# A change to a kernel

A Trainium2 kernel in raw Bass. Each change is traced through the code before it is run; then its result is given, and at the end why.

## The inputs

The reference program's inputs, by name, type and shape:

~~~text
x: float32 [8192, 128]
adj: int32 [8192, 8192]
L0_gnn_W: float32 [128, 128]
L0_gnn_a: float32 [256, 1]
L1_gnn_W: float32 [128, 128]
L1_gnn_a: float32 [64, 1]
L1_gnn_gamma: float32 [128]
L1_gnn_beta: float32 [128]
L2_gnn_W: float32 [128, 128]
L2_gnn_b: float32 [128]
L3_gnn_W_w: float32 [128, 128]
L3_gnn_W_b: float32 [128]
L3_gnn_a: float32 [256, 1]
~~~

## The kernel

This version passes the check below. Parts that the changes do not touch are left out, as marked.

~~~python
# ... lines 1 to 6 stand in the diff
I32 = mybir.dt.int32
U8 = mybir.dt.uint8
U16 = mybir.dt.uint16
ALU = mybir.AluOpType
ACT = mybir.ActivationFunctionType
AX = mybir.AxisListType
RMAX = bass.bass_isa.ReduceOp.max
P = 128
BW = 2048
BANK = 512
SLOTS = 4
QR = 4
CAP = 80.0
EPS = 1e-5
CODE_SCALE = 40.0
CODE_BIAS = 0.4054651 - CODE_SCALE
BIT_GT0 = 5
# ... lines 24 to 41 stand in the diff
    NT = N // P
    NB = N // BW
    BT = BW // P
    NQ = NT // SLOTS
    TURNS = NQ // QR
    BK = BW // BANK
    NG = -(-BT // GT)
    with ExitStack() as ctx:
        def sb(name, shape, dt):
            return ctx.enter_context(nc.sbuf_tensor(name, shape, dt))
        def sem(name):
            return ctx.enter_context(nc.semaphore(name))
        code_dram = nc.dram_tensor("code_dram", [NB * NT, P, BW], U8, kind="Internal").ap()
# ... lines 55 to 63 stand in the diff
        code_f8 = code[:, :, :].bitcast(F8)
        quads = adj_sb[:, :, :].rearrange("p s w -> p (s w)")
        quad_u8 = quads.bitcast(U8).rearrange("p (c s w) -> p c s w", c=QR, s=SLOTS)
        mask_u16 = prob[:, :, :].rearrange("p s w -> p (s w)").bitcast(U16).rearrange(
            "p (m s h w) -> p m s h w", m=MR, s=SLOTS, h=2)
        mask = prob[:, :, :].rearrange("p s w -> p (s w)").bitcast(F16).rearrange(
            "p (m s w) -> p m s w", m=MR, s=SLOTS)
        quad_u16 = quads.bitcast(U16).rearrange("p (c s w) -> p c s w", c=QR, s=SLOTS)
        sums_t = sb("sums_t", [P, BW], F32)
        res = sb("res", [P, BT, D], F32)
# ... lines 74 to 80 stand in the diff
        inv_n = sb("inv_n", [P, P], F32)
# ... lines 82 to 91 left out
        b3_col = sb("b3_col", [P, 1], F32)
# ... lines 93 to 118 stand in the diff
        x_loaded = sem("x_loaded")
        x_t_in = [sem(f"x_t_in{n}") for n in range(4)]
# ... lines 121 to 126 stand in the diff
        s0_ready = sem("s0_ready")
        s0_used = sem("s0_used")
# ... lines 129 to 134 stand in the diff
        def of(layer, name):
            key = f"l{layer}_{name}"
            if key not in named:
                named[key] = sem(key)
            return named[key]
        LAYERS = (0, 1, 2, 3)
# ... lines 141 to 180 stand in the diff
            for dst, src in ((w_raw[:, 0, :], w0), (w_tr[0], w0_t), (w_raw[:, 1, :], w1), (w_raw[:, 2, :], w2_t),
# ... lines 182 to 191 left out
            for k in range(SLOTS):
                sp.dma_start(adj_sb[:, k, :], adj[k]).then_inc(adj_in[k], 16)
            with sp.Fori(1, NB * NQ) as q:
                for k in range(SLOTS):
# ... lines 196 to 209 stand in the diff
                            sp.wait_ge(of(layer, "prob_ready"), (turn - 1) * (QR * SLOTS) + (c + 1) * SLOTS)
                        else:
                            sp.wait_ge(of(layer, "mask_ready"), (turn - 1) * QR + (c + 1))
# ... lines 213 to 229 left out
        def _(act):
            def exps(layer):
                al = ATTENTION[layer]
# ... lines 233 to 253 stand in the diff
                nc.scalar.activation(xs[:, k, 1:D], src[:, j, 1:D], ACT.Identity, scale=v_nat[:, j],
                                     bias=v_mean[:, j]).then_inc(of(layer, "xs_ready"), 1)
                nc.scalar.copy(xs[:, k, 0:1], v_nat[:, j]).then_inc(of(layer, "xs_ready"), 1)
            def take_sums(layer, ib):
# ... lines 258 to 264 stand in the diff
            def pieces(layer, ib):
# ... lines 266 to 286 left out
                def put_result():
# ... lines 288 to 292 left out
                    nc.scalar.copy(x_cur[:, bass.ds(ib * BT, BT), :], res[:, :, :]).then_inc(of(layer, "x_stored"), 1)
                    for g in range(BK):
# ... lines 295 to 300 stand in the diff
                    late[f"deviations_{n}a"] = lambda n=n: deviations(n, upper)
# ... lines 302 to 309 stand in the diff
                for k in range(SLOTS):
                    step = ib * NT + q * SLOTS + k
                    j = bass.ds(q * SLOTS + k, 1)
                    if layer == 0:
                        act.wait_ge(adj_in[k], (ib * NQ + q) * 16 + 16)
                        act.wait_ge(code_stored[k], (ib * NQ + q) * 16 + 16)
                    stationary(layer, j, k, step + 1)
                    if layer == 0:
                        nc.scalar.activation(code_f8[:, k, :].rearrange("p (a h) -> p h a", h=2),
                                             adj_sb[:, k, :].rearrange("p (h a) -> p h a", h=2), ACT.Exp,
                                             scale=CODE_SCALE, bias=code_bias[:, 0:1], saturate=False)\
                            .then_inc(adj_coded, 1)
# ... lines 322 to 327 stand in the diff
                        take_sums(layer, ib - 1)
                    late[k]()
# ... lines 330 to 356 stand in the diff
                        piece()
            act.wait_ge(out_stored, 16 * NB + 16)
        @block.vector
        def _(dve):
            count = [0]
            def link(ins):
                count[0] += 1
                ins.then_inc(dve_chain, 1)
                dve.wait_ge(dve_chain, count[0])
            def prepare_weights():
# ... lines 367 to 380 left out
                link(nc.vector.tensor_scalar(proj[1][:, 0:D], epi[0][:, 0:D], 1.0 / SPLIT, None, ALU.mult))
                link(nc.vector.tensor_scalar(proj[2][:, 0:D], epi[0][:, D:2 * D], 1.0 / SPLIT, None, ALU.mult))
# ... lines 383 to 392 stand in the diff
                    nc.vector.tensor_copy(s_nat[:, ib * BT:(ib + 1) * BT, :], SNAT).then_inc(s0_used, 1)
            def add_h(n):
                if n == 0:
                    dve.wait_ge(x_loaded, 16)
                dve.wait_ge(h_ready, n + 1)
                nc.vector.tensor_tensor(x_cur[:, 4 * n:4 * n + 4, :], epi[n % EB][:, :].rearrange("p (t d) -> p t d", d=D),
                                        x_in[:, 4 * n:4 * n + 4, :], ALU.add).then_inc(h_used, 1)
            def sum_x(ib):
                nc.vector.tensor_reduce(x_part[:, ib, :], x_in[:, ib * BT:(ib + 1) * BT, :].rearrange("p t d -> p d t"),
                                        AX.X, ALU.add).then_inc(of(0, "sum_ready"), 1)
            def mean_copy(layer):
# ... lines 404 to 408 left out
                if layer == 3:
                    ins = nc.vector.tensor_tensor(mean_b[:, :], MEAN, b3_b[:, :], ALU.add)
                else:
# ... lines 412 to 451 stand in the diff
                norms = LAYER_NORMS[layer]
# ... lines 453 to 458 left out
                def residual(groups):
# ... lines 460 to 478 left out
                    for g in groups:
                        for t in range(g * GT, min(g * GT + GT, BT)):
# ... lines 481 to 484 left out
                            else:
                                ins = nc.vector.scalar_tensor_tensor(
# ... lines 487 to 499 stand in the diff
                def scales(n):
                    dve.wait_ge(of(layer, "std_ready"), ib * norms + (n + 1))
                    tie(nc.vector.reciprocal(stat[:, 3, :], stat[:, 2, :]))
                    nc.vector.tensor_tensor(stat[:, 4, :], stat[:, 3, :], stat[:, 0, :], ALU.mult)\
                        .then_inc(of(layer, "scales_ready"), 1)
# ... lines 505 to 511 left out
                def finish():
                    if layer + 1 in MEAN_ROWS:
                        dve.wait_ge(of(layer, "x_stored"), ib + 2)
# ... lines 515 to 533 stand in the diff
                for pair in range(0, SLOTS, 2):
# ... lines 535 to 540 stand in the diff
                    for k in range(pair, pair + 2):
# ... lines 542 to 547 left out
            def codes_in(layer, ib, turn, c):
                dve.wait_ge(of(layer, f"code_in{c}"), (ib * TURNS + turn) * 16 + 16)
# ... lines 550 to 564 stand in the diff
                nc.vector.tensor_scalar(quad_u16[:, c, :, :], quad_u16[:, c, :, :], 0x101 << BIT_GT0, None,
                                        ALU.bitwise_and).then_inc(of(3, "mask_ready"), 1)
                dve.wait_ge(of(3, "mask_ready"), ib * NQ + q + 1)
                for k in range(SLOTS):
                    dve.wait_ge(of(3, "t_ready"), ib * NT + q * SLOTS + (k + 1))
                    halves = prob[:, k, :].rearrange("p (h a) -> p h a", h=2)
                    nc.vector.scalar_tensor_tensor(halves, halves, 1.0,
# ... lines 572 to 582 stand in the diff
                if layer == 3:
                    dve.sem_inc(out_stored, 16)
                else:
                    dve.sem_inc(of(layer, "x_stored"), 1)
# ... lines 587 to 607 stand in the diff
        @block.tensor
        def _(pe):
            def prepare_weights():
# ... lines 611 to 614 left out
                nc.tensor.matmul(epi[1][:, 0:2], w_tr[0], a_cols[:, 0:2], start=True, stop=True)
                nc.tensor.matmul(epi[1][:, 2:4], w_tr[1], a_cols[:, 2:4], start=True, stop=True)
# ... lines 617 to 625 stand in the diff
                        mm = nc.tensor.matmul(SNAT[:, t, :], x_t_sb[ib][:, t * P:(t + 1) * P], sv0[:, :],
                                              start=True, stop=True)
                    mm.then_inc(s0_ready, 1)
# ... lines 629 to 636 stand in the diff
                                          w_raw[:, 0, :], start=True, stop=True)
                mm.then_inc(h_ready, 1)
# ... lines 639 to 650 stand in the diff
                mm.then_inc(of(layer, "col_ready"), 1)
# ... lines 652 to 675 stand in the diff
                            k = t - g * GT
                            mm = nc.tensor.matmul(epi[g % EB][:, k * (D + 1):(k + 1) * (D + 1)],
                                                  sums_t[:, t * P:(t + 1) * P], proj[layer][:, :], start=True, stop=True)
                        mm.then_inc(of(layer, "proj_ready"), 1)
                def next_s():
                    pe.wait_ge(of(layer, "normed"), ib + 1)
                    for g in range(BK):
                        if g >= EB:
                            pe.wait_ge(of(layer, "tr_copied"), ib * BK + (g - EB + 1))
                        for k in range(4):
# ... lines 686 to 696 stand in the diff
                q = turn * QR + c
                first, last = is_at(turn, 0) and c == 0, is_at(turn, TURNS - 1) and c == QR - 1
# ... lines 699 to 702 left out
                for k in range(SLOTS):
# ... lines 704 to 708 left out
                    for h in range(1 if layer in ATTENTION else 2):
                        for b in range(BK):
                            if start and h == 0:
                                pe.wait_ge(of(layer, "sums_ready"), ib * BK + (b + 1))
                            if layer in ATTENTION:
# ... lines 714 to 729 stand in the diff
            for n in range(BK):
# ... lines 731 to 751 stand in the diff
                if layer >= 2:
                    for piece in pieces(layer, NB - 1).values():
# ... lines 754 to 766 left out
def kernel(**inputs):
# ... lines 768 to 774 left out
    for name, lay in _LAYOUT.items():
        a = _np.ascontiguousarray(lay(inputs))
        arrays[f"in_{name}"] = a
        args.append(nc.dram_tensor(f"in_{name}", a.shape, _mybir.dt.from_np(a.dtype), kind="ExternalInput").ap())
# ... lines 779 to 782 left out
~~~

## The check

Each version is built for the chip and then run in the instruction-level simulator with its race detector on. The run must end, and the outputs must be finite and agree with the reference within bounds. A version can fail by a data race, a semaphore race, a deadlock, NaN or inf, wrong values, a read of memory that it has not written, or a refusal by the build. The simulator fills memory that was never written with NaN and refuses most reads of bytes that still belong to an earlier tile.

## Change 1, to the kernel above

~~~diff
--- before.py
+++ after.py
@@ -1,6 +1,7 @@
 import concourse.bass as bass
 from concourse import mybir
 from contextlib import ExitStack
+from math import exp
 F32 = mybir.dt.float32
 F16 = mybir.dt.float16
 F8 = mybir.dt.float8e5
@@ -24,18 +25,20 @@
 BIT_EQ1 = 1
 BIT_2_M7 = 13
 MR = 2
-POS = 16
 PLACES = {
-    "attention": {"project_1": 0, "project_2": 3, "residual_1": 4, "residual_2": 7, "means_0": 8,
-                  "deviations_0a": 9, "deviations_0b": 10, "scales_0": 12, "normalize_0a": 13, "normalize_0b": 14,
-                  "put": 15, "next_s": 15, "finish": 15},
-    "mask": {"project_1": 0, "project_2": 3, "residual_1": 4, "residual_2": 7, "means_0": 7,
-             "deviations_0a": 8, "deviations_0b": 8, "scales_0": 10, "normalize_0a": 11, "normalize_0b": 11,
-             "own_norm": 12, "means_1": 12, "deviations_1a": 13, "deviations_1b": 13, "scales_1": 15,
-             "normalize_1a": 15, "normalize_1b": 15, "put": 12, "next_s": 12, "finish": 15},
+    "attention": {"project_1": 0, "project_2": 3, "project_3": 6, "residual_1": 4, "residual_2": 7,
+                  "residual_3": 10, "mean_rows": 13, "means_0": 16, "deviations_0a": 17, "deviations_0b": 18,
+                  "scales_0": 21, "normalize_0a": 22, "normalize_0b": 23, "put": 27, "finish": 27, "split": 29},
+    "mask": {"project_1": 0, "project_2": 2, "project_3": 4, "residual_1": 4, "residual_2": 6,
+             "residual_3": 8, "mean_rows": 9, "means_0": 10, "deviations_0a": 11, "deviations_0b": 11,
+             "scales_0": 13, "normalize_0a": 14, "normalize_0b": 14, "own_norm": 16, "means_1": 17,
+             "deviations_1a": 17, "deviations_1b": 17, "scales_1": 20, "normalize_1a": 21,
+             "normalize_1b": 21, "put": 15, "next_s": 14, "finish": 23, "split": 23},
 }
+PLACES_OF_TURN = {"attention": QR * SLOTS, "mask": QR * SLOTS // 2}
 GT = 3
 EB = 3
+PROJECTIONS = 3
 SPLIT = 4096.0
 def graph_layers(nc, x, x_t, adj, w0, w0_t, a0, w1, gamma, beta, w2_t, b2, w3, w3_t, a3, b3, out):
     N, D = x.shape
@@ -55,9 +58,9 @@
         code_quads = code_dram.rearrange("(n s) p w -> n p s w", s=SLOTS)
         x_in = sb("x_in", [P, NT, D], F32)
         x_cur = sb("x_cur", [P, NT, D], F32)
-        shared = sb("shared", [P, NT * D], F32)
-        w_row = shared[:, :]
-        parts = shared[:, :].bitcast(F16).rearrange("p (h t d) -> p h t d", h=2, t=NT)
+        w_row = sb("w_row", [P, N], F32)
+        parts = {layer: ap.bitcast(F16).rearrange("p (b h t d) -> p b h t d", b=NB, h=2, t=BT)
+                 for layer, ap in ((1, w_row[:, :]), (2, x_in[:, :, :].rearrange("p t d -> p (t d)")))}
         adj_sb = sb("adj_sb", [P, SLOTS, BW], I32)
         prob = sb("prob", [P, SLOTS, BW], F32)
         code = sb("code", [P, SLOTS, BW], U8)
@@ -74,7 +77,7 @@
         sq = sb("sq", [P, BW], F32)
         sq3 = sq[:, :].rearrange("p (t d) -> p t d", d=D)
         x_t_sb = [prob[:, 3, :], res[:, :, :].rearrange("p t d -> p (t d)"), sq[:, :], sums_t[:, :]]
-        diag = [prob[:, n, 0:BANK] for n in range(2)]
+        s1_wide = {layer: sb(f"s1_wide{layer}", [P, P], F32) for layer in (0, 3)}
         xs = sb("xs", [P, SLOTS, D], F32)
         ident = sb("ident", [P, P], F32)
         ones = sb("ones", [P, P], F32)
@@ -93,26 +96,25 @@
         b2_row = sb("b2_row", [1, D], F32)
         b3_wide = prob[:, 2, 2 * D:3 * D]
         b3_b = sb("b3_b", [P, D], F32)
-        sv0 = sb("sv0", [P, 3], F32)
-        sv3 = sb("sv3", [P, 2], F32)
-        c3 = sb("c3", [P, 2], F32)
-        s_nat = sb("s_nat", [P, NT, 3], F32)
+        sv0 = sb("sv0", [P, 2], F32)
+        sv3 = sb("sv3", [P, 1], F32)
+        c3 = sb("c3", [P, 1], F32)
+        s_nat = sb("s_nat", [P, NT, 2], F32)
         x_part = sb("x_part", [P, NB, D], F32)
         mean_b = sb("mean_b", [P, D], F32)
         t_wide = fold_t[:, :]
         s_max = sb("s_max", [P, 2], F32)
-        w_log = sb("w_log", [P, NT], F32)
-        s2_rel = sb("s2_rel", [P, NT], F32)
-        w_nat = sb("w_nat", [P, NT], F32)
+        w_bias = sb("w_bias", [P, 1], F32)
         r_nat = sb("r_nat", [P, NT], F32)
         v_nat = sb("v_nat", [P, NT], F32)
         v_mean = sb("v_mean", [P, NT], F32)
         den = sb("den", [P, 4, BT], F32)
+        s2_rel = den[:, :, :].rearrange("p a t -> p (a t)")
         stat = sb("stat", [P, 5, BT], F32)
         acc = ctx.enter_context(nc.psum_tensor("acc", [P, BK, BANK], F32))
         epi = [ctx.enter_context(nc.psum_tensor(f"epi{n}", [P, BANK], F32)) for n in range(EB)]
         small = ctx.enter_context(nc.psum_tensor("small", [P, BANK], F32))
-        SNAT = small[:, 16:16 + 3 * BT].rearrange("p (t c) -> p t c", c=3)
+        SNAT = small[:, 16:16 + 2 * BT].rearrange("p (t c) -> p t c", c=2)
         MEAN = small[:, 128:256]
         COL = small[:, 256:257]
         weights_in = sem("weights_in")
@@ -121,6 +123,7 @@
         consts_ready = sem("consts_ready")
         fold_ready = sem("fold_ready")
         fold_products = sem("fold_products")
+        s1_wide_ready = sem("s1_wide_ready")
         weights_ready = sem("weights_ready")
         h_ready = sem("h_ready")
         h_used = sem("h_used")
@@ -129,6 +132,7 @@
         dve_chain = sem("dve_chain")
         adj_in = [sem(f"adj_in{k}") for k in range(SLOTS)]
         adj_coded = sem("adj_coded")
+        quad_used = sem("quad_used")
         code_stored = [sem(f"code_stored{k}") for k in range(SLOTS)]
         out_stored = sem("out_stored")
         named = {}
@@ -141,40 +145,44 @@
         ATTENTION = {0: 0.01, 3: 0.2}
         MEAN_ROWS = (0, 1, 3)
         LAYER_NORMS = {0: 1, 1: 2, 2: 1, 3: 1}
-        S_NEXT = {2: 2}
         def is_at(index, n):
             return isinstance(index, int) and index == n
         def kind(layer):
             return "attention" if layer in ATTENTION else "mask"
+        def nothing():
+            pass
+        NOTHING = [nothing] * (QR * SLOTS)
+        def at_places(layer, items):
+            per_turn = PLACES_OF_TURN[kind(layer)]
+            late = [[] for _ in range(max([place for place, _ in items] + [0]) // per_turn * per_turn + per_turn)]
+            for place, piece in items:
+                late[place].append(piece)
+            return [(lambda those=those: [piece() for piece in those]) for those in late]
+        def placed(layer, pieces):
+            return at_places(layer, [(PLACES[kind(layer)][name], piece) for name, piece in pieces.items()])
         def blocks(eng, layer, quad, first_late, after_first, pieces, peel_last=False):
-            straight = 1 if layer in ATTENTION else 2
-            per_quad = POS // (straight * QR)
+            per_turn = PLACES_OF_TURN[kind(layer)]
+            per_quad = per_turn // QR
+            def turn_of(ib, turn, late):
+                for c in range(QR):
+                    quad(ib, turn, c, late[c * per_quad:(c + 1) * per_quad])
             def one(ib, late):
-                for n in range(straight * QR):
-                    quad(ib, n // QR, n % QR, late[n * per_quad:(n + 1) * per_quad])
-                turn_ends = TURNS - 1 if peel_last else TURNS
+                straight = len(late) // per_turn
+                for turn in range(straight):
+                    turn_of(ib, turn, late[turn * per_turn:(turn + 1) * per_turn])
+                turn_ends = max(TURNS - 1 if peel_last else TURNS, straight)
                 if turn_ends - straight > 1:
                     with eng.Fori(straight, turn_ends) as turn:
-                        for c in range(QR):
-                            quad(ib, turn, c, NOTHING)
-                else:
-                    for c in range(QR):
-                        quad(ib, straight, c, NOTHING)
-                if peel_last:
-                    for c in range(QR):
-                        quad(ib, TURNS - 1, c, NOTHING)
+                        turn_of(ib, turn, NOTHING)
+                else:
+                    for turn in range(straight, turn_ends):
+                        turn_of(ib, turn, NOTHING)
+                for turn in range(turn_ends, TURNS):
+                    turn_of(ib, turn, NOTHING)
             one(0, first_late)
             after_first()
             with eng.Fori(1, NB) as ib:
                 one(ib, placed(layer, pieces(ib - 1)))
-        def nothing():
-            pass
-        NOTHING = [nothing] * POS
-        def placed(layer, pieces):
-            late = [[] for _ in range(POS)]
-            for name, piece in pieces.items():
-                late[PLACES[kind(layer)][name]].append(piece)
-            return [lambda those=those: [piece() for piece in those] for those in late]
         block = ctx.enter_context(nc.Block())
         @block.sync
         def _(sp):
@@ -196,14 +204,20 @@
                     sp.wait_ge(of(0, "prob_ready"), (q - 1) * SLOTS + (k + 1))
                     sp.wait_ge(adj_coded, (q - 1) * SLOTS + (k + 1))
                     sp.dma_start(adj_sb[:, k, :], adj[q * SLOTS + k]).then_inc(adj_in[k], 16)
-            for k in range(SLOTS):
-                sp.wait_ge(code_stored[k], 16 * NB * NQ + 16)
-            sp.wait_ge(of(0, "prob_ready"), NB * NT)
             for layer in (1, 2, 3):
-                if layer > 1:
-                    sp.wait_ge(of(layer - 1, "mask_ready"), NB * NQ)
                 for c in range(QR):
+                    if layer == 1:
+                        sp.wait_ge(of(0, "prob_ready"), NB * NT - SLOTS + (c + 1))
+                        sp.wait_ge(adj_coded, NB * NT - SLOTS + (c + 1))
+                        if c == 0:
+                            for k in range(SLOTS):
+                                sp.wait_ge(code_stored[k], 16 * NB * NQ)
+                    else:
+                        sp.wait_ge(of(layer - 1, "mask_ready"), NB * NQ - QR + (c + 1))
                     sp.dma_start(quad_u8[:, c, :, :], code_quads[c]).then_inc(of(layer, f"code_in{c}"), 16)
+                if layer == 1:
+                    for k in range(SLOTS):
+                        sp.wait_ge(code_stored[k], 16 * NB * NQ + 16)
                 with sp.Fori(1, NB * TURNS) as turn:
                     for c in range(QR):
                         if layer in ATTENTION:
@@ -233,21 +247,20 @@
                 act.wait_ge(of(layer, "logs_ready"), 1)
                 if layer:
                     act.wait_ge(of(layer - 1, "x_stored"), NB + 1)
-                nc.scalar.activation(w_nat[:, :], w_log[:, :], ACT.Exp).then_inc(of(layer, "exps_ready"), 1)
-                nc.scalar.activation(r_nat[:, :], s2_rel[:, :], ACT.Exp, scale=1.0 - al)\
+                nc.scalar.activation(r_nat[:, :], s2_rel, ACT.Exp, scale=1.0 - al)\
                     .then_inc(of(layer, "exps_ready"), 1)
-                nc.scalar.activation(v_nat[:, :], s2_rel[:, :], ACT.Exp, scale=al)\
+                nc.scalar.activation(v_nat[:, :], s2_rel, ACT.Exp, scale=al)\
                     .then_inc(of(layer, "exps_ready"), 1)
-            def row_copies(layer):
-                with act.Fori(0, NT // 8) as g:
-                    for n in range(2):
-                        act.wait_ge(of(layer, "row_ready"), g * 2 + (n + 1))
-                        nc.scalar.copy(w_row[:, bass.ds((g * 2 + n) * BANK, BANK)], epi[n][:, :])\
-                            .then_inc(of(layer, "row_copied"), 1)
-            def split_hi(layer, ib, stored):
-                act.wait_ge(of(layer - 1, "x_stored"), stored)
-                nc.scalar.activation(parts[:, 0, ib * BT:(ib + 1) * BT, 1:D], x_cur[:, ib * BT:(ib + 1) * BT, 1:D],
-                                     ACT.Copy, scale=SPLIT).then_inc(of(layer, "hi_ready"), 1)
+            def first_rows(g):
+                act.wait_ge(of(0, "row_ready"), g + 1)
+                src = acc[:, g, :] if g < BK else small[:, :]
+                nc.scalar.activation(w_row[:, g * BANK:(g + 1) * BANK], src, ACT.Exp, scale=1.0 - ATTENTION[0],
+                                     bias=w_bias[:, 0:1]).then_inc(of(0, "row_exps"), 1)
+            def last_rows(ib):
+                if ib == 0:
+                    act.wait_ge(of(3, "s1_copied"), NB * BK + EB)
+                nc.scalar.activation(w_row[:, ib * BW:(ib + 1) * BW], w_row[:, ib * BW:(ib + 1) * BW], ACT.Exp,
+                                     scale=1.0 - ATTENTION[3], bias=w_bias[:, 0:1]).then_inc(of(3, "row_exps"), BK)
             def stationary(layer, j, k, count):
                 act.wait_ge(of(layer, "prob_used"), count)
                 src = x_in if layer == 0 else x_cur
@@ -258,7 +271,7 @@
                 if layer in ATTENTION:
                     act.wait_ge(of(layer, "prob_used"), ib * NT + (NT + SLOTS))
                 else:
-                    act.wait_ge(of(layer, "quad_used"), ib * NQ + (NQ + MR))
+                    act.wait_ge(quad_used, ((layer - 1) * NB + ib) * NQ + (NQ + MR))
                 for b in range(BK):
                     nc.scalar.copy(sums_t[:, b * BANK:(b + 1) * BANK], acc[:, b, :])\
                         .then_inc(of(layer, "sums_ready"), 1)
@@ -295,6 +308,15 @@
                         act.wait_ge(of(layer, "tr_ready"), ib * BK + (g + 1))
                         nc.scalar.copy(sq[:, g * BANK:(g + 1) * BANK], epi[g % EB][:, :])\
                             .then_inc(of(layer, "tr_copied"), 1)
+                    for g in range(BK):
+                        act.wait_ge(of(3, "s1_ready"), ib * BK + (g + 1))
+                        nc.scalar.copy(w_row[:, bass.ds(ib * BW + g * BANK, BANK)], epi[g % EB][:, :])\
+                            .then_inc(of(3, "s1_copied"), 1)
+                def split():
+                    act.wait_ge(of(layer, "x_stored"), ib + 2)
+                    nc.scalar.activation(parts[layer + 1][:, bass.ds(ib, 1), 0, :, 1:D].rearrange("p b t d -> p (b t) d"),
+                                         x_cur[:, bass.ds(ib * BT, BT), 1:D],
+                                         ACT.Copy, scale=SPLIT).then_inc(of(layer + 1, "hi_ready"), 1)
                 upper, lower = range(BT // 2), range(BT // 2, BT)
                 late = {}
                 for n in range(norms):
@@ -302,8 +324,7 @@
                     late[f"deviations_{n}b"] = lambda n=n: deviations(n, lower)
                     late[f"normalize_{n}a"] = lambda n=n: normalize(n, upper)
                     late[f"normalize_{n}b"] = lambda n=n: normalize(n, lower)
-                if layer > 1:
-                    late["put"] = put_result
+                late.update({"put": put_result} if layer > 1 else {"split": split})
                 return late
             def attention_quad(layer, ib, turn, c, late):
                 q = turn * QR + c
@@ -322,6 +343,10 @@
                         act.wait_ge(adj_coded, step + 1)
                         act.dma_start(code_dram[step], code[:, k, :]).then_inc(code_stored[k], 16)
                     else:
+                        if k == 0 and c == 0 and is_at(turn, 0) and is_at(ib, 0):
+                            act.wait_ge(of(3, "row_capped"), 1)
+                        elif k == 0 and c == 0 and is_at(turn, 0):
+                            act.wait_ge(of(3, "row_capped"), ib + 1)
                         nc.scalar.activation(prob[:, k, :], w_row[:, bass.ds(ib * BW, BW)], ACT.Relu,
                                              scale=r_nat[:, j], bias=minus_1[:, 0:1]).then_inc(of(3, "t_ready"), 1)
                     if k == 1 and c == 0 and is_at(turn, 0) and not is_at(ib, 0):
@@ -330,27 +355,28 @@
             def mask_quad(layer, ib, turn, c, late):
                 if c == 0 and is_at(turn, 0) and not is_at(ib, 0):
                     take_sums(layer, ib - 1)
-                if late is not NOTHING:
-                    late[0]()
-                    late[1]()
+                late[0]()
+                late[1]()
             act.wait_ge(consts_ready, 7)
             for k in range(SLOTS):
                 act.sem_inc(code_stored[k], 16)
             for layer in LAYERS:
                 if layer in ATTENTION:
                     exps(layer)
-                    row_copies(layer)
+                    if layer == 0:
+                        for g in range(BK):
+                            first_rows(g)
+                        late = at_places(0, [(g + 1, lambda g=g: first_rows(g)) for g in range(BK, NB * BK)])
+                    else:
+                        last_rows(0)
+                        late = at_places(3, [(4 * ib - 2, lambda ib=ib: last_rows(ib)) for ib in range(1, NB)])
                     act.wait_ge(of(layer, "bias_ready"), 1)
-                    blocks(act, layer, lambda ib, turn, c, late: attention_quad(layer, ib, turn, c, late), NOTHING, nothing,
+                    blocks(act, layer, lambda ib, turn, c, late: attention_quad(layer, ib, turn, c, late), late, nothing,
                            lambda ib: pieces(layer, ib))
                 else:
                     take_sums(layer - 1, NB - 1)
-                    for ib in range(NB - 1):
-                        split_hi(layer, ib, NB)
-                    late = placed(layer, pieces(layer - 1, NB - 1))
-                    late[POS - 1] = lambda last=late[POS - 1]: (last(), split_hi(layer, NB - 1, NB + 1))
-                    blocks(act, layer, lambda ib, turn, c, late: mask_quad(layer, ib, turn, c, late), late, nothing,
-                           lambda ib: pieces(layer, ib))
+                    blocks(act, layer, lambda ib, turn, c, late: mask_quad(layer, ib, turn, c, late),
+                           placed(layer, pieces(layer - 1, NB - 1)), nothing, lambda ib: pieces(layer, ib))
                 if layer >= 2:
                     take_sums(layer, NB - 1)
                     for piece in pieces(layer, NB - 1).values():
@@ -383,10 +409,14 @@
                 link(nc.vector.tensor_copy(proj[3][:, 0:D], epi[0][:, 2 * D:3 * D]))
                 link(nc.vector.tensor_copy(proj[2][0:1, 0:D], b2_row[:, :]))
                 link(nc.vector.tensor_copy(proj[3][0:1, 0:D], b3_b[0:1, :]))
-                link(nc.vector.memset(sv0[:, 2:3], 1.0 / D))
-                link(nc.vector.tensor_copy(sv0[:, 0:2], epi[1][:, 0:2]))
-                link(nc.vector.tensor_copy(sv3[:, :], epi[1][:, 2:4]))
-                nc.vector.tensor_copy(c3[:, :], epi[1][:, 4:6]).then_inc(weights_ready, 1)
+                nc.vector.tensor_scalar(s1_wide[0][:, :], ones[:, :], epi[1][:, 0:1], None, ALU.mult)\
+                    .then_inc(s1_wide_ready, 1)
+                link(nc.vector.memset(sv0[:, 1:2], 1.0 / D))
+                link(nc.vector.tensor_copy(sv0[:, 0:1], epi[1][:, 1:2]))
+                link(nc.vector.tensor_copy(sv3[:, :], epi[1][:, 3:4]))
+                nc.vector.tensor_scalar(s1_wide[3][:, :], ones[:, :], epi[1][:, 2:3], None, ALU.mult)\
+                    .then_inc(s1_wide_ready, 1)
+                nc.vector.tensor_reduce(c3[:, :], epi[1][:, 4:6], AX.X, ALU.add).then_inc(weights_ready, 1)
             def first_s():
                 for ib in range(NB):
                     dve.wait_ge(s0_ready, ib + 1)
@@ -412,40 +442,36 @@
                     ins = nc.vector.tensor_copy(mean_b[:, :], MEAN)
                 ins.then_inc(of(layer, "mean_ready"), 1)
                 dve.wait_ge(of(layer, "mean_ready"), 1)
+            def cap_row(layer, ib):
+                dve.wait_ge(of(layer, "row_exps"), (ib + 1) * BK)
+                nc.vector.tensor_scalar(w_row[:, ib * BW:(ib + 1) * BW], w_row[:, ib * BW:(ib + 1) * BW], exp(CAP), None,
+                                        ALU.min).then_inc(of(layer, "row_capped"), 1)
             def attention_rows(layer):
                 al = ATTENTION[layer]
                 if layer == 0:
                     dve.wait_ge(s0_used, NB)
                 else:
                     dve.wait_ge(of(2, "s_copied"), NB + 1)
-                    for c in range(2):
-                        link(nc.vector.tensor_scalar(s_nat[:, :, c], s_nat[:, :, c], c3[:, c:c + 1], None, ALU.add))
-                nc.vector.tensor_reduce(s_max[:, 0:1], s_nat[:, :, 1], AX.X, ALU.max)\
+                nc.vector.tensor_reduce(s_max[:, 0:1], s_nat[:, :, 0], AX.X, ALU.max)\
                     .then_inc(of(layer, "smax_ready"), 1)
                 if layer == 0:
                     for n in range(BK):
                         add_h(n)
                 dve.wait_ge(of(layer, "s_all"), 1)
-                link(nc.vector.tensor_scalar(w_log[:, :], s_nat[:, :, 0], s_max[:, 1:2], 1.0 - al, ALU.add, ALU.mult))
-                link(nc.vector.tensor_scalar(w_log[:, :], w_log[:, :], CAP, None, ALU.min))
-                nc.vector.tensor_scalar(s2_rel[:, :], s_nat[:, :, 1], s_max[:, 1:2], None, ALU.subtract)\
+                if layer == 0:
+                    nc.vector.tensor_scalar(w_bias[:, :], s_max[:, 1:2], 1.0 - al, None, ALU.mult)
+                else:
+                    nc.vector.tensor_scalar(w_bias[:, :], s_max[:, 1:2], c3[:, 0:1], 1.0 - al, ALU.add, ALU.mult)
+                nc.vector.tensor_scalar(s2_rel, s_nat[:, :, 0], s_max[:, 1:2], None, ALU.subtract)\
                     .then_inc(of(layer, "logs_ready"), 1)
-                dve.wait_ge(of(layer, "exps_ready"), 3)
-                with dve.Fori(0, NT // 8) as g:
-                    for n in range(2):
-                        dve.wait_ge(of(layer, "row_copied"), g * 2 + (n + 1))
-                        for k in range(4):
-                            t = bass.ds(g * 8 + (n * 4 + k), 1)
-                            nc.vector.tensor_scalar(diag[n][:, k * P:(k + 1) * P], ident[:, :], w_nat[:, t], None,
-                                                    ALU.mult).then_inc(of(layer, "diag_ready"), 1)
+                dve.wait_ge(of(layer, "exps_ready"), 2)
                 if layer == 0:
-                    nc.vector.scalar_tensor_tensor(v_mean[:, :], v_nat[:, :], -1.0, s_nat[:, :, 2], ALU.mult,
+                    nc.vector.scalar_tensor_tensor(v_mean[:, :], v_nat[:, :], -1.0, s_nat[:, :, 1], ALU.mult,
                                                    ALU.mult).then_inc(of(layer, "bias_ready"), 1)
                 else:
                     nc.vector.memset(v_mean[:, :], 0.0).then_inc(of(layer, "bias_ready"), 1)
-                dve.wait_ge(of(layer, "row_copied"), NT // 4 + 2)
-                dve.wait_ge(of(layer, "exps_ready"), 3)
-            CHAIN = {0: 16, 1: 21, 2: 10, 3: 16}
+                cap_row(layer, 0)
+            CHAIN = {0: 19, 1: 24, 2: 11, 3: 19}
             def pieces(layer, ib):
                 done = [0]
                 mean_rows = layer in MEAN_ROWS
@@ -487,13 +513,15 @@
                                     res[:, t, :], src, den[:, 3, t:t + 1],
                                     x_cur[:, bass.ds(ib * BT + t, 1), :].rearrange("p a d -> p (a d)"), ALU.mult, ALU.add)
                         ins.then_inc(of(layer, "proj_read"), 1)
-                def finish_residual():
-                    dve.wait_ge(of(layer, "proj_read"), ib * NG + (NG + EB))
+                def take_mean():
                     if mean_rows:
+                        dve.wait_ge(of(layer, "proj_read"), ib * NG + (NG + EB))
                         tie(nc.vector.tensor_tensor(sq3, den[:, 1, :].unsqueeze(2).to_broadcast([P, BT, D]),
                                                     mean_b[:, :].unsqueeze(1).to_broadcast([P, BT, D]), ALU.mult))
                         tie(nc.vector.tensor_tensor(res[:, :, :], res[:, :, :], sq3, ALU.add))
-                def means():
+                def means(n):
+                    if n == 0:
+                        dve.wait_ge(of(layer, "proj_read"), ib * NG + (NG + EB))
                     tie(nc.vector.tensor_reduce(stat[:, 4, :], res[:, :, :], AX.X, ALU.add))
                     nc.vector.tensor_scalar(stat[:, 0, :], stat[:, 4, :], -1.0 / D, None, ALU.mult)\
                         .then_inc(of(layer, "means_ready"), 1)
@@ -515,19 +543,27 @@
                         nc.vector.tensor_reduce(x_part[:, bass.ds(ib, 1), :].rearrange("p a d -> p (a d)"),
                                                 x_cur[:, bass.ds(ib * BT, BT), :].rearrange("p t d -> p d t"),
                                                 AX.X, ALU.add).then_inc(of(layer + 1, "sum_ready"), 1)
-                    if layer in S_NEXT:
+                    if layer == 2:
                         dve.wait_ge(of(layer, "s_ready"), ib + 1)
-                        nc.vector.tensor_copy(s_nat[:, bass.ds(ib * BT, BT), 0:2], SNAT[:, :, 0:2])\
+                        nc.vector.tensor_copy(s_nat[:, bass.ds(ib * BT, BT), 0:1], SNAT[:, :, 0:1])\
                             .then_inc(of(layer, "s_copied"), 1)
                     assert done[0] == CHAIN[layer], (layer, done[0])
-                def second_residual():
-                    residual(range(EB, NG))
-                    finish_residual()
-                late = {"residual_1": lambda: residual(range(EB)), "residual_2": second_residual, "means_0": means,
-                        "scales_0": lambda: scales(0)}
+                def split():
+                    dve.wait_ge(of(layer + 1, "hi_ready"), ib + 1)
+                    hi_lo = parts[layer + 1][:, bass.ds(ib, 1), :, :, :].rearrange("p b h t d -> p (b h) t d")
+                    for h in range(2):
+                        nc.vector.tensor_scalar(hi_lo[:, h, :, 0:1], ones[:, 0:BT].unsqueeze(2), 1.0 - h, None, ALU.mult)
+                    nc.vector.scalar_tensor_tensor(hi_lo[:, 1, :, 1:D], x_cur[:, bass.ds(ib * BT, BT), 1:D], SPLIT,
+                                                   hi_lo[:, 0, :, 1:D], ALU.mult, ALU.subtract)\
+                        .then_inc(of(layer + 1, "lo_ready"), 1)
+                late = {f"residual_{n + 1}": lambda n=n: residual(range(n * NG // PROJECTIONS, (n + 1) * NG // PROJECTIONS))
+                        for n in range(PROJECTIONS)}
+                late.update(mean_rows=take_mean, means_0=lambda: means(0), scales_0=lambda: scales(0))
                 if norms == 2:
-                    late.update(own_norm=own_norm, means_1=means, scales_1=lambda: scales(1))
+                    late.update(own_norm=own_norm, means_1=lambda: means(1), scales_1=lambda: scales(1))
                 late["finish"] = finish
+                if layer < 2:
+                    late["split"] = split
                 return late
             def adjacency_quad(ib, turn, c, late):
                 q = turn * QR + c
@@ -535,6 +571,8 @@
                     step = ib * NT + q * SLOTS + pair
                     for k in range(pair, pair + 2):
                         j = bass.ds(q * SLOTS + k, 1)
+                        if k == 0 and c == 0 and is_at(turn, 0):
+                            dve.wait_ge(of(0, "row_capped"), 1 if is_at(ib, 0) else ib + 1)
                         dve.wait_ge(of(0, "prob_used"), step + (k - pair + 1))
                         nc.vector.tensor_scalar(prob[:, k, :], w_row[:, bass.ds(ib * BW, BW)], r_nat[:, j],
                                                 1.0, ALU.mult, ALU.max).then_inc(of(0, "t_ready"), 1)
@@ -550,15 +588,14 @@
             def mask_quad(layer, ib, turn, c, late):
                 bit = BIT_EQ1 if layer == 2 else BIT_GT0
                 codes_in(layer, ib, turn, c)
-                dve.wait_ge(of(layer, "quad_used"), ib * NQ + turn * QR + (c + 1))
+                dve.wait_ge(quad_used, ((layer - 1) * NB + ib) * NQ + turn * QR + (c + 1))
                 nc.vector.tensor_scalar(mask_u16[:, c % MR, :, 0, :], quad_u16[:, c, :, :], 1 << bit, BIT_2_M7 - bit,
                                         ALU.bitwise_and, ALU.logical_shift_left)
                 nc.vector.tensor_scalar(mask_u16[:, c % MR, :, 1, :], quad_u16[:, c, :, :], 1 << (bit + 8),
                                         BIT_2_M7 - bit - 8, ALU.bitwise_and, ALU.logical_shift_left)\
                     .then_inc(of(layer, "mask_ready"), 1)
-                if late is not NOTHING:
-                    late[0]()
-                    late[1]()
+                late[0]()
+                late[1]()
             def attention_quad(ib, turn, c, late):
                 q = turn * QR + c
                 codes_in(3, ib, turn, c)
@@ -572,11 +609,6 @@
                                                    quad_u8[:, c, k, :].rearrange("p (a h) -> p h a", h=2),
                                                    ALU.add, ALU.mult).then_inc(of(3, "prob_ready"), 1)
                     late[k]()
-            def split_lo(layer, ib):
-                bt = slice(ib * BT, (ib + 1) * BT)
-                dve.wait_ge(of(layer, "hi_ready"), ib + 1)
-                nc.vector.scalar_tensor_tensor(parts[:, 1, bt, 1:D], x_cur[:, bt, 1:D], SPLIT, parts[:, 0, bt, 1:D],
-                                               ALU.mult, ALU.subtract).then_inc(of(layer, "lo_ready"), 1)
             prepare_weights()
             first_s()
             for layer in LAYERS:
@@ -587,21 +619,14 @@
                 after_first = (lambda: mean_copy(layer)) if layer in MEAN_ROWS else nothing
                 if layer in ATTENTION:
                     attention_rows(layer)
-                    late = NOTHING
+                    caps = [(8 + 4 * ib if layer == 0 else 4 * ib, lambda ib=ib: cap_row(layer, ib)) for ib in range(1, NB)]
                     if layer == 0:
-                        late = [lambda n=n: sum_x(n) if n < NB else add_h(n) for n in range(POS)]
-                    blocks(dve, layer, adjacency_quad if layer == 0 else attention_quad, late, after_first,
-                           lambda ib: pieces(layer, ib))
-                else:
-                    dve.wait_ge(of(layer, "hi_ready"), 1)
-                    link(nc.vector.memset(parts[:, 0, :, 0:1], 1.0))
-                    link(nc.vector.memset(parts[:, 1, :, 0:1], 0.0))
-                    for ib in range(NB - 1):
-                        split_lo(layer, ib)
-                    late = placed(layer, pieces(layer - 1, NB - 1))
-                    late[POS - 1] = lambda last=late[POS - 1]: (last(), split_lo(layer, NB - 1))
-                    blocks(dve, layer, lambda ib, turn, c, late: mask_quad(layer, ib, turn, c, late), late, after_first,
-                           lambda ib: pieces(layer, ib))
+                        caps += [(n, lambda n=n: sum_x(n) if n < NB else add_h(n)) for n in range(NT // 4)]
+                    blocks(dve, layer, adjacency_quad if layer == 0 else attention_quad, at_places(layer, caps),
+                           after_first, lambda ib: pieces(layer, ib))
+                else:
+                    blocks(dve, layer, lambda ib, turn, c, late: mask_quad(layer, ib, turn, c, late),
+                           placed(layer, pieces(layer - 1, NB - 1)), after_first, lambda ib: pieces(layer, ib))
                 if layer >= 2:
                     for piece in pieces(layer, NB - 1).values():
                         piece()
@@ -617,9 +642,21 @@
                 nc.tensor.matmul(epi[1][:, 4:6], b3_wide, a_cols[:, 2:4], start=True, stop=True)\
                     .then_inc(fold_products, 1)
                 pe.wait_ge(weights_ready, 1)
+            def row_product(g):
+                pe.wait_ge(s1_wide_ready, 1)
+                if g >= BK:
+                    pe.wait_ge(s0_used, NB)
+                    pe.wait_ge(of(0, "row_exps"), g)
+                b = g % BK
+                nc.tensor.matmul(acc[:, b, :] if g < BK else small[:, :], s1_wide[0][:, :],
+                                 x_t_sb[g // BK][:, b * BANK:(b + 1) * BANK], start=True, stop=True)\
+                    .then_inc(of(0, "row_ready"), 1)
             def first_s():
                 for ib in range(NB):
                     pe.wait_ge(x_t_in[ib], 16)
+                    if ib == 0:
+                        for g in range(BK):
+                            row_product(g)
                     if ib:
                         pe.wait_ge(s0_used, ib)
                     for t in range(BT):
@@ -629,8 +666,6 @@
             def h_products(n):
                 if n >= EB:
                     pe.wait_ge(h_used, n - EB + 1)
-                if n == BK:
-                    pe.wait_ge(of(0, "row_copied"), NT // 4 + 2)
                 for k in range(4):
                     t = n % BK * 4 + k
                     mm = nc.tensor.matmul(epi[n % EB][:, k * D:(k + 1) * D], x_t_sb[n // BK][:, t * P:(t + 1) * P],
@@ -639,12 +674,12 @@
             def mean_products(layer):
                 pe.wait_ge(of(layer, "sum_ready"), NB)
                 if layer == 0:
-                    pe.wait_ge(s0_used, NB)
+                    pe.wait_ge(of(0, "row_exps"), NB * BK)
                     for b in range(NB):
                         mm = nc.tensor.matmul(MEAN, inv_n[:, :], x_part[:, b, :], start=(b == 0), stop=(b == NB - 1))
                     mm.then_inc(of(0, "mean_product"), 1)
                     return
-                if layer - 1 in S_NEXT:
+                if layer == 3:
                     pe.wait_ge(of(layer - 1, "s_copied"), NB + 1)
                 for b in range(NB):
                     mm = nc.tensor.matmul(COL, x_part[:, b, :], inv_n[:, 0:1], start=(b == 0), stop=(b == NB - 1))
@@ -652,24 +687,12 @@
                 pe.wait_ge(of(layer, "col_copied"), 1)
                 nc.tensor.matmul(MEAN, t_wide, w_raw[:, layer, :], start=True, stop=True)\
                     .then_inc(of(layer, "mean_product"), 1)
-            def row_products(layer):
-                if layer == 0:
-                    pe.wait_ge(h_used, BK)
-                else:
-                    pe.wait_ge(of(2, "s_copied"), NB + 1)
-                pe.sem_inc(of(layer, "row_copied"), 2)
-                with pe.Fori(0, NT // 8) as g:
-                    for n in range(2):
-                        pe.wait_ge(of(layer, "row_copied"), g * 2 + (n + 1))
-                        pe.wait_ge(of(layer, "diag_ready"), g * 8 + (n * 4 + 4))
-                        nc.tensor.matmul(epi[n][:, :], ones[:, :], diag[n], start=True, stop=True)\
-                            .then_inc(of(layer, "row_ready"), 1)
             def pieces(layer, ib):
                 def project(groups):
                     if groups[0] == 0:
                         pe.wait_ge(of(layer, "sums_ready"), ib * BK + 2 * BK)
-                        if layer in S_NEXT:
-                            pe.wait_ge(of(layer, "s_copied"), ib + 1)
+                        if layer == 2:
+                            pe.wait_ge(of(3, "s1_copied"), ib * BK + EB)
                     for g in groups:
                         pe.wait_ge(of(layer, "proj_read"), ib * NG + (g + 1))
                         for t in range(g * GT, min(g * GT + GT, BT)):
@@ -686,11 +709,18 @@
                             mm = nc.tensor.transpose(epi[g % EB][:, k * P:(k + 1) * P], res[:, g * 4 + k, :], ident[:, :])
                         mm.then_inc(of(layer, "tr_ready"), 1)
                     pe.wait_ge(of(layer, "tr_copied"), ib * BK + BK)
+                    pe.wait_ge(of(2, "s_copied"), ib + 1)
                     for t in range(BT):
-                        mm = nc.tensor.matmul(SNAT[:, t, 0:2], sq[:, t * P:(t + 1) * P], sv3[:, :], start=True, stop=True)
+                        mm = nc.tensor.matmul(SNAT[:, t, 0:1], sq[:, t * P:(t + 1) * P], sv3[:, :], start=True, stop=True)
                     mm.then_inc(of(layer, "s_ready"), 1)
-                late = {"project_1": lambda: project(range(EB)), "project_2": lambda: project(range(EB, NG))}
-                if layer in S_NEXT:
+                    for g in range(BK):
+                        if g >= EB:
+                            pe.wait_ge(of(3, "s1_copied"), ib * BK + (g + 1))
+                        nc.tensor.matmul(epi[g % EB][:, :], s1_wide[3][:, :], sq[:, g * BANK:(g + 1) * BANK],
+                                         start=True, stop=True).then_inc(of(3, "s1_ready"), 1)
+                late = {f"project_{n + 1}": lambda n=n: project(range(n * NG // PROJECTIONS, (n + 1) * NG // PROJECTIONS))
+                        for n in range(PROJECTIONS)}
+                if layer == 2:
                     late["next_s"] = next_s
                 return late
             def quad(layer, ib, turn, c, late):
@@ -714,16 +744,16 @@
                                 mm = nc.tensor.matmul(acc[:, b, :], xs[:, k, :], prob[:, k, b * BANK:(b + 1) * BANK],
                                                       start=start, stop=stop)
                             else:
-                                w = parts[:, h, bass.ds(q * SLOTS + k, 1), :].rearrange("p a d -> p (a d)")
+                                w = parts[layer][:, bass.ds(turn, 1), h, c * SLOTS + k, :].rearrange("p a d -> p (a d)")
                                 mm = nc.tensor.matmul(acc[:, b, :], w, mask[:, c % MR, k, b * BANK:(b + 1) * BANK],
                                                       start=start and h == 0, stop=stop and h == 1)
                     if layer in ATTENTION:
                         mm.then_inc(of(layer, "prob_used"), 1)
                     elif k == SLOTS - 1:
-                        mm.then_inc(of(layer, "quad_used"), 1)
+                        mm.then_inc(quad_used, 1)
                     if layer in ATTENTION:
                         late[k]()
-                    elif k % 2 and late is not NOTHING:
+                    elif k % 2:
                         late[k // 2]()
             prepare_weights()
             first_s()
@@ -731,21 +761,24 @@
                 h_products(n)
             for layer in LAYERS:
                 if layer in ATTENTION:
-                    row_products(layer)
                     pe.sem_inc(of(layer, "prob_used"), SLOTS)
-                else:
-                    pe.sem_inc(of(layer, "quad_used"), MR)
+                elif layer == 1:
+                    pe.sem_inc(quad_used, MR)
                 if layer:
                     pe.wait_ge(of(layer - 1, "sums_ready"), NB * BK + BK)
                 pe.sem_inc(of(layer, "proj_read"), EB)
                 pe.sem_inc(of(layer, "sums_ready"), BK)
-                if layer in S_NEXT:
-                    pe.sem_inc(of(layer, "s_copied"), 1)
-                late = NOTHING
+                if layer == 2:
+                    pe.sem_inc(of(2, "s_copied"), 1)
+                    pe.sem_inc(of(3, "s1_copied"), EB)
                 if layer == 0:
-                    late = [lambda n=n: h_products(n + BK - 1) if 1 <= n <= NT // 4 - BK else None for n in range(POS)]
+                    pe.wait_ge(of(0, "row_exps"), BK)
+                    late = at_places(0, [(g - BK + 1, lambda g=g: (h_products(g), row_product(g)))
+                                         for g in range(BK, NB * BK)])
                 elif layer < 3:
                     late = placed(layer, pieces(layer - 1, NB - 1))
+                else:
+                    late = NOTHING
                 blocks(pe, layer, lambda ib, turn, c, late: quad(layer, ib, turn, c, late), late,
                        (lambda: mean_products(layer)) if layer in MEAN_ROWS else nothing,
                        lambda ib: pieces(layer, ib), peel_last=True)
~~~

### Trace

1. Hunks in order.
- Header: `exp` imported; new `PLACES`, `PLACES_OF_TURN`, `PROJECTIONS`.
- SBUF: `shared` becomes `w_row`; `parts[1]` is a view of `w_row`, `parts[2]` of `x_in`. `diag`, `w_log`, `w_nat` go; `s1_wide`, `w_bias` come; `s2_rel` aliases `den`; `s_nat` and `SNAT` have two columns.
- Semaphores: `s1_wide_ready`; one `quad_used` for layers 1 and 2.
- `blocks`: the straight turns follow from `len(late)`.
- SP: code prefetch starts per slot.
- ACT: `first_rows`, `last_rows`, `split`, copies to `w_row`.
- DVE: `s1_wide` writes, `cap_row`, `take_mean`, `split`; `split_lo` and the block with `dve.wait_ge(of(layer, "hi_ready"), 1)` are removed.
- PE: `row_product`, `s1` matmuls, three projections, shared `quad_used`.

2. Space. Removed per partition are `w_log`, `s2_rel`, `w_nat` (3 × 256 bytes at NT = 64) and 256 bytes of `s_nat`. Added are 1024 bytes of `s1_wide`, plus 4 for `w_bias`; `sv0`, `sv3` and `c3` each lose 4. The sum of these sizes does not grow.

3. Row arithmetic. `s1_wide[0]` is `ones` times `epi[1][:, 0:1]`, so the matmul with `x_t_sb` puts s1 on all partitions. `w_bias` is (1-al)·max, and for layer 3 it also holds the sum of both `c3` parts. The old maximum held the second part, so the values agree. `exp` then `min` with `exp(CAP)` equals the old order where the `exp` stays finite. The sum over `epi[1][:, 4:6]` is fp32, and VectorE may read PSUM scalars.

4. Can ACT read `w_bias` too early? It is written just before the operation with `logs_ready`, on the same queue. The Trainium skill calls VectorE a strict FIFO; the mask pair in the earlier code increments only on its second instruction in the same way. `exps` waits for `logs_ready`, and `first_rows` follows it.

5. PSUM of `row_product`. For g = 0..3 it writes `acc`; PE then has `pe.wait_ge(of(0, "row_exps"), BK)` before layer 0's products. For g = 4, `small` needs `s0_used` = NB and `row_exps` = 4; for g = 15, `row_exps` = 15. MEAN waits for 16. No bank has a reader and a writer at once.

6. Could layer 0 deadlock? PE at place p = g-3 has finished p+1 steps, so `prob_used` is at least p+5. It needs `first_rows(g-1)`, at ACT place p+3, whose step needs p+4. `h_products(g)` needs `add_h(g-3)` at DVE place p, which needs at most p+2. Caps sit at 12, 16, 20 and need `row_exps` 8, 12, 16 from ACT places 8, 12, 16. All advance.

7. Projections, NG = 6, pairs of groups. In mask layers PE place 2 waits for group 0 in DVE place 4; DVE quad 2 needs `quad_used` 3, meaning PE quad 0 finished, and it has. PE place 4 waits for group 2 in DVE place 6, which needs PE quad 1, also finished. Place 14 waits on ACT and an earlier DVE `finish`. No cycle appears. The ties that `CHAIN` counts are partly in left-out lines.

8. `blocks` trips with TURNS = 4. PE layer 1 has eight places, so turn 0 is straight, turns 1 and 2 are a loop, and turn 3 is peeled. PE layer 2 has 16: turns 0, 1, then 2, then 3. DVE with 24 places runs turns 0 to 2, then 3. First and last flags stay integers. The wait on `lo_ready` stands in lines left out.

9. Aliases. Block ib of `parts[1]` covers exactly `w_row[:, ib*BW:(ib+1)*BW]`. ACT writes it after `x_stored` ib+2, behind block ib's sums, so the DVE reads are over. `x_in` is last read in layer 0. Layer 2 refills `w_row` after `s1_ready`, behind layer 1's products. `last_rows(0)` waits for `s1_copied` 19 = 16 + 3. `den` is rewritten only behind `exps_ready` 2.

10. SP prefetch. `quad_u8[:, c]` is 8192 bytes, exactly `adj_sb[:, c, :]`. The waits name slot c of the last quad for both readers. `code_stored` = 16·NB·NQ means all but the last store has landed, and quads 0 to 3 were stored long before. This closes for `adj_sb`, but no wait here concerns PE.

11. The removed `hi_ready` wait. What did it order? In the earlier version ACT ran `take_sums(layer - 1, NB - 1)`, which waits for every `prob_used` of layer 0, and only then `split_hi`. So DVE's wait for `hi_ready` of layer 1 also proved that PE had read all of `prob`. Now `hi_ready` of layer 1 is counted by `split` and waited for late, at place 23.

12. What now guards `prob`? `mask` is a view of `prob`: m = 0 covers slots 0 and 1, m = 1 slots 2 and 3. DVE's last adjacency steps wait for `prob_used` up to 256, which with the initial 4 proves 252 steps. Steps 252 to 255 may still be reading slots 0 to 3. DVE's first layer 1 quad then waits for `code_in0` (step 10: no PE edge) and `dve.wait_ge(quad_used, ... 1)`.

13. Who makes `quad_used` 1? `pe.sem_inc(quad_used, MR)`, by 2, placed after layer 0's blocks and before `pe.wait_ge(of(layer - 1, "sums_ready"), NB * BK + BK)`. It is attached to no matmul. The Trainium skill's PSUM page says a sequencer-only increment waits only for dispatch of prior instructions and is no completion signal. TensorE's queue is 64 deep, so the last 16 matmuls can be in flight. Quads 0 and 1 of layer 1 therefore write all of `prob` with no completion edge from their readers. Whether the detector counts `sem_inc` as sequencer-only is not printed.

14. Is layer 1 to 2 equally exposed? Quad 0 of layer 2 needs 65; with the initial 2, 63 matmul-attached increments are in, so quad 62, the last user of m = 0, is finished. The shared semaphore closes that boundary. Only layer 0 to 1 rests on the bare increment.

15. Remaining. `.then_inc(of(3, "row_exps"), BK)` adds 4 from one compute instruction, while the Trainium skill's overview speaks of increments of 1; a refusal is possible but less supported. Layer 3's caps (DVE places 4, 8, 12) follow ACT places 2, 6, 10.

16. Weighing. Values, PSUM and waits hold elsewhere. The strongest fault is the unordered overwrite of `prob` by the first masks of layer 1 against layer 0's last matmuls. The forecast is a data race there, with doubt over how the detector models `sem_inc`.

Verdict before the run: it fails with a data race (chance of passing: 40 in 100).

### Result

The version failed with a data race.

~~~text
RaceCondition: Single-core race (core 0)
WRITE(prob) without proper synchronization with prior op READ(prob) which is PE instruction #1211, but this WRITE is only synchronized with PE instructions through #1210.
Prior Instruction I-8309 :  PE Matmult wait:S[l0_xs_ready]>=R[PE_tmp_8306] out=[dt.float32@acc_set:[[2048, 128], [1, 512]]] in=[dt.float32@prob_set:[[8192, 128], [1, 512]], dt.float32@xs_set:[[512, 128], [1, 128]]] start_tensor_calc=False stop_tensor_calc=False tile_size=(128, 128) tile_position=(0, 0) 
Current Instruction I-5235 : DVE TensorScalarPtr wait:S[quad_used]>=1 out=[dt.uint16@prob_set:[[16384, 128], [2048, 4], [1, 1024]]] in=[dt.uint16@adj_sb_set:[[16384, 128], [1, 4096]], 32, 8] op0=AluOpType.bitwise_and reverse0=False op1=AluOpType.logical_shift_left reverse1=False apply_transpose=False is_tensor_scalar_addr=False is_scalar_tensor_tensor=False is_tensor_tensor_scan=False negate_second_output=False 
~~~

## Trying a fix

Steps 11 to 13 found it. DVE I-5235, the first mask write, passes quad_used>=1 on the bare increment, synchronized through PE #1210 only, while PE #1211 (I-8309) still reads prob for layer 0. DVE must first wait for all matmul-attached prob_used increments.

~~~diff
--- before.py
+++ after.py
@@ -626,4 +626,6 @@
                            after_first, lambda ib: pieces(layer, ib))
                 else:
+                    if layer == 1:
+                        dve.wait_ge(of(0, "prob_used"), NB * NT + SLOTS)
                     blocks(dve, layer, lambda ib, turn, c, late: mask_quad(layer, ib, turn, c, late),
                            placed(layer, pieces(layer - 1, NB - 1)), after_first, lambda ib: pieces(layer, ib))
~~~

The initial SLOTS plus one matmul-attached increment per step make NB * NT + SLOTS, the count that take_sums already awaits, so every layer 0 read of prob is over. DVE has by then supplied all of layer 0's inputs, so PE can reach it and no cycle arises. Layer 2 is covered by the shared count and layer 3 by ACT's take_sums. The remaining risk is a later fault in split or the layer 3 rows, whose waits partly stand in left-out lines. Chance of passing: 80 in 100.

The patched version passed the check.

The run confirms that the wait for 260 ends the race; the patched version was not run on a chip. It cures the fault but adds more order than needed: "must first wait for all" is too strong, because quad 0 overwrites slots 0 and 1 only and needs 258. Given up is the overlap of quad 0's masks with steps 254 and 255. Moving `pe.sem_inc(quad_used, MR)` behind PE's `sums_ready` wait would also close it, because ACT's sums copies come after 260; this was not run, and it makes the masks wait for those copies as well.

## Why change 1 failed

The deciding rule is in the Trainium skill's PSUM page: a sequencer-only increment waits for dispatch, not completion. In the earlier kernel `dve.wait_ge(of(layer, "hi_ready"), 1)` stood before these masks, and `split_hi` followed `take_sums`, which waits for `prob_used` 192 + 68 = 260. The change removed that chain. A chip could therefore overwrite `prob` under running matmuls; how often is not run.

The trace in hindsight. The forecast was right. Steps 11 to 13 decided it, and their 256, 252 and 16 recount correctly.

Step 8 is false in "PE layer 2 has 16": its first block takes `pieces(1, ...)`, without `next_s`, so the last place is 4 and there are 8 places; only later blocks have 16.

Step 11 is false in "waited for late, at place 23": that holds for the last block; the other three wait at place 29 inside layer 0. Neither orders layer 0's last reads before the first masks: those three come too early to cover them, and place 23 comes after the masks of quads 0 and 1.

Step 13's doubt about `sem_inc` is settled by the message: it does not order the reads. Step 15's doubt over `BK` as an increment is settled for the build and simulator: the patched version keeps it and passes. Steps 7 and 8 lean on left-out lines.

To carry over. When a change removes or moves a wait at the boundary between two phases that alias one buffer, check which completion of the old readers that wait also proved, and accept a bare `sem_inc` on the readers' engine in its place only where that engine has first waited for something that proves those reads complete, or has executed an explicit drain after them.
